# A change to a kernel

A Trainium2 kernel in raw Bass. Each change is traced through the code before it is run; then its result is given, and at the end why.

## The inputs

From the reference program:

~~~python
kernel_name = 'mk_xattn_ffn_d1_seqx_r8_ae4e09'
~~~

The reference program's inputs, by name, type and shape:

~~~text
x: float32 [8, 128, 128]
ctx_1024: float32 [8, 128, 128]
L0_xattn_wq: float32 [128, 128]
L0_xattn_bq: float32 [128]
L0_xattn_wk: float32 [128, 128]
L0_xattn_bk: float32 [128]
L0_xattn_wv: float32 [128, 128]
L0_xattn_bv: float32 [128]
L0_xattn_wo: float32 [128, 128]
L0_xattn_bo: float32 [128]
L0_ffn_norm_scale: float32 [128]
L0_ffn_gate_w: float32 [32, 128]
L0_ffn_gate_b: float32 [32]
L0_ffn_w1: float32 [32, 256, 128]
L0_ffn_b1: float32 [32, 256]
L0_ffn_w2: float32 [32, 128, 128]
L0_ffn_b2: float32 [32, 128]
~~~

## The kernel

This version passes the check below. Parts that the changes do not touch are left out, as marked.

~~~python
from contextlib import ExitStack
import numpy as np
import concourse.bass as bass
from concourse import mybir
F32 = mybir.dt.float32
BF16 = mybir.dt.bfloat16
I32 = mybir.dt.int32
U32 = mybir.dt.uint32
ALU = mybir.AluOpType
ACT = mybir.ActivationFunctionType
AX = mybir.AxisListType
P = 128
B = 8
D = 128
H = 16
DK = D // H
G = 4
HP = H // 2
E = 32
K = 4
FF = 128
TOK = B * P
TILES = 64
PAIRS = TILES // 2
ACT_ROWS = 2
U = 4
ROW = D + 4
LIMIT = 7.0
ALPHA = 1.702
EPS = 1e-5
C_ID, C_TRI, C_IOTA, C_BASE, C_CODE, C_P, C_DUMMY, C_STEP = 0, 128, 256, 288, 320, 352, 353, 417
C_PAIR = C_STEP + B
C_END = C_PAIR + 1
NB = 3 * D
# ... lines 35 to 48 left out
def build(nc, x, ctxT, wqT, wkvT, small_b, woT, bo, scale, gateT, gate_b, w1T, w2T, b12, consts, out):
    ctx = ExitStack()
    def sb(name, shape, dt=F32):
        return ctx.enter_context(nc.sbuf_tensor(name, shape, dt))
    def sem(name):
        return ctx.enter_context(nc.semaphore(name))
    with ctx:
        routed = nc.dram_tensor("routed", (E * TOK, ROW), F32, kind="Internal").ap()
        returned = nc.dram_tensor("returned", (K * TOK + TILES * P, D), F32, kind="Internal").ap()
        bias_d = nc.dram_tensor("bias_parts", (3, P * 96), BF16, kind="Internal").ap()
# ... lines 59 to 107 left out
        on = sb("on", [P, D])
# ... lines 109 to 112 left out
        ve2 = sb("ve2", [P, 1])
        rs2 = sb("rs2", [P, 1])
        xr = sb("xr", [P, B, D])
        st3 = sb("st3", [P, B, 6])
# ... lines 117 to 120 left out
        c3 = sb("c3", [P, B])
        tmp = sb("tmp", [P, D])
        rows = sb("rows", [P, 2, K, ROW])
        tT = sb("tT", [P, P])
        top = sb("top", [P, 8])
# ... lines 126 to 136 left out
        pos = sb("pos", [P, 2, K], U32)
# ... lines 138 to 173 left out
        scores = [ctx.enter_context(nc.psum_tensor(f"scores{i}", [P, 1024], F32)) for i in range(2)]
        bank = [scores[0][:, 0:512], scores[0][:, 512:1024], scores[1][:, 0:512], scores[1][:, 512:1024]]
        bank += [ctx.enter_context(nc.psum_tensor(f"bank{i}", [P, 512], F32))[:, :] for i in range(4, 8)]
# ... lines 177 to 240 left out
        ve2_done = sem("ve2_done")
        rs2_done = sem("rs2_done")
        tmp_done = sem("tmp_done")
        code_set = sem("code_set")
        t_done = sem("t_done")
        tT_mm = sem("tT_mm")
        tT_done = sem("tT_done")
# ... lines 248 to 257 left out
        plhot_done = sem("plhot_done")
        pos_done = sem("pos_done")
# ... lines 260 to 270 left out
        sent = [sem("sent0"), sem("sent1")]
        sent_rows = [sem("sent_rows0"), sem("sent_rows1")]
        cnt_mm = sem("cnt_mm")
        plan_step = sem("plan_step")
# ... lines 275 to 302 left out
        def steps(fn, engine):
            fn(0, 0, True, False, False, True)
            fn(0, 1, True, True, False, True)
            with engine.Fori(1, B // 2 - 1) as n:
                fn(n, 0, True, True, True, True)
                fn(n, 1, True, True, True, True)
            fn(B // 2 - 1, 0, True, True, True, True)
            fn(B // 2 - 1, 1, True, True, True, False)
            fn(B // 2, 0, False, True, True, False)
            fn(B // 2, 1, False, False, True, False)
        def pair_steps(fn, engine):
            for i in range(U):
                fn(0, i, True, True, i >= 2, i >= 3)
            for i in range(U):
                fn(1, i, True, True, True, True)
            with engine.Fori(2, PAIRS // U - 1) as n:
                for i in range(U):
                    fn(n, i, True, True, True, True)
            for i in range(U):
                fn(PAIRS // U - 1, i, i < U - 1, True, True, True)
            for i in range(3):
                fn(PAIRS // U, i, False, False, i < 2, True)
        def from_slot(n, i, q):
            return not isinstance(n, int) or U * n + i >= q
        def table(engine, kind, row, start, count, top):
            _, vals = nc.values_load_multi_w_load_instructions(
                tab[0:1, row, bass.ds(start, count)], engines=(kind,), min_val=0, max_val=top,
                skip_runtime_bounds_check_because="the plan clamps the expert to E-1 and the row to the expert's")
            return list(vals)
        def weighted_sum(engine, bs):
            engine.wait_ge(w_done, 1)
            engine.wait_ge(xr_done, B)
            for k in range(K):
                for b in bs:
                    if k:
                        engine.wait_ge(acc_done[b], k)
                    else:
                        engine.wait_ge(fin_ld[b], 16)
                    engine.scalar_tensor_tensor(out=acc[:, b, :], in0=fin[:, b, k, :], scalar=w_all[:, b, k:k + 1],
                                                in1=acc[:, b, :] if k else xr[:, b, :],
                                                op0=ALU.mult, op1=ALU.add).then_inc(acc_done[b], 1)
        @block.sync
        def _(sp):
# ... lines 346 to 349 left out
            sp.dma_start(x_sb[:, 4:8, :], x_rows[:, 4:8]).then_inc(x_ld[1], 16)
            sp.dma_start(cst[:, :], consts).then_inc(cst_ld, 16)
            sp.dma_start(wkv_sb[:, :], wkvT).then_inc(wqkv_ld, 16)
            sp.dma_start(wq_sb[:, :], wqT).then_inc(wqkv_ld, 16)
            sp.dma_start(cT_all[:, 0:2, :], ctx_rows[:, 0:2]).then_inc(c_ld[0], 16)
            sp.wait_ge(ssplit, 5)
            sp.dma_start(small_rows[:, :], sb_part[0:1, :, :]).then_inc(sbias_out, 16)
            sp.dma_start(cT_all[:, 2:8, :], ctx_rows[:, 2:8]).then_inc(c_ld[1], 16)
            sp.dma_start(wo_sb[:, :], woT).then_inc(wo_ld, 16)
            sp.dma_start(gate_sb[:, :], gateT).then_inc(wo_ld, 16)
            sp.dma_start(b_sb[:, :], b12).then_inc(bias_ld, 16)
            sp.wait_ge(zero_set, 1)
            sp.dma_start(routed.rearrange("(e r) c -> r e c", e=E)[0:P],
                         zeros[:, None, :].to_broadcast([P, E, ROW])).then_inc(filled, 16)
            sp.wait_ge(c_ld[1], 16)
            sp.wait_ge(yT_done, 2)
            def load_row(r):
                sp.dma_start(yc[:, r % 2, 0, :], yT_all[:, r, :]).then_inc(yc_ld[r % 2], 16)
                sp.dma_start(yc[:, r % 2, 1, :], cT_all[:, r, :]).then_inc(yc_ld[r % 2], 16)
            def count_sent(r):
                sp.wait_ge(sent[r % 2], 16 * K * (r // 2 + 1))
                sp.sem_inc(sent_rows[r % 2], 1)
            load_row(3)
            load_row(4)
            for b in range(B):
                if b in (5, 6):
                    sp.wait_ge(proj_mm, b - 1)
                    load_row(b)
                    count_sent(b - 5)
                e0, e1 = b * E // B, (b + 1) * E // B
                sp.dma_start(w1_sb[:, e0:e1, :], w1T[:, e0:e1, :]).then_inc(ffw_ld, 16)
                sp.dma_start(w2_sb[:, e0:e1, :], w2T[:, e0:e1, :]).then_inc(ffw_ld, 16)
                if b == 3:
                    sp.wait_ge(bsplit, 5)
                    sp.dma_start(bias_d[:, 0:P * 64].rearrange("r (p c) -> p r c", p=P), b_part[:, :, 0:64]).then_inc(bias_out, 16)
                    sp.dma_start(bias_d[:, P * 64:].rearrange("r (p c) -> p r c", p=P), b_part[:, :, 64:96]).then_inc(bias_out, 16)
                if b == B - 1:
                    sp.wait_ge(bias_out, 32)
                    sp.dma_start(bias_rows[:, :], bias_d).then_inc(bias_out, 16)
            for r in range(2, B - 2):
                count_sent(r)
            sp.wait_ge(tab_done, 1)
            for par in range(2):
                sp.wait_ge(sent[par], 16 * K * (B // 2))
            def load_pairs(n, again):
                for i in range(U):
                    if i % 2 == 0:
                        r = table(sp, mybir.EngineType.SP, 1, 2 * U * n + 2 * i, 4, E * TOK - P)
                    if again:
                        sp.wait_ge(xtT_mm, U * n + i - U + 1)
                        sp.wait_ge(code_done, U * n + i - U + 1)
                    for h in range(2):
                        sp.dma_start(xt[:, i, h, :], routed[bass.ds(r[2 * (i % 2) + h], P), :]).then_inc(xt_ld[i], 16)
            load_pairs(0, False)
            with sp.Fori(1, PAIRS // U) as n:
                load_pairs(n, True)
            for i in range(U):
                sp.wait_ge(back[i], 32 * (PAIRS // U))
            order = (2, 0, 3, 1, 4, 5, 6, 7)
            for b in order:
                src = returned[0:K * TOK, :].rearrange("(k b p) d -> b p k d", k=K, p=P)
                sp.dma_start(fin[:, b, :, :], src[b]).then_inc(fin_ld[b], 16)
            for b in (2, 3, 4, 0, 1, 5, 6, 7):
                sp.wait_ge(acc_done[b], K)
                sp.dma_start(out[b * P:(b + 1) * P, :], acc[:, b, :]).then_inc(out_st, 16)
            sp.wait_ge(out_st, 16 * B)
        @block.gpsimd
        def _(pool):
            pool.memset(zeros[:, :], 0.0).then_inc(zero_set, 1)
            pool.memset(half_neg[:, :], -0.5).then_inc(pool_set, 1)
            pool.memset(v_ext[:, :, :, :], 0.0).then_inc(pool_set, 1)
            pool.memset(mx_part[:, :, :], 0.0).then_inc(pool_set, 1)
            pool.memset(rows[:, :, :, :], 0.0).then_inc(pool_set, 1)
            pool.memset(m_sum[:, :], 0.0).then_inc(msum_done, 1)
            for par in range(2):
                pool.sem_inc(sent_rows[par], 1)
            pool.wait_ge(pool_set, 4)
            pool.memset(v_ext[:, :, :, DK:DK + 1], 1.0).then_inc(pool_set, 1)
            for h in range(2):
                pool.wait_ge(ve1_done, h + 1)
                pool.tensor_tensor(rs1[:, 4 * h:4 * h + 4], ve1[:, 4 * h:4 * h + 4], half_neg[:, 0:4],
                                   ALU.pow).then_inc(rs1_done, 1)
            pool.wait_ge(x_ld[0], 16)
            pool.wait_ge(x_ld[1], 16)
            pool.wait_ge(ln_ld, 48)
            pool.tensor_tensor(xbo[:, :, :], x_sb[:, :, :], bo_sb[:, None, :].to_broadcast([P, B, D]),
                               ALU.add).then_inc(xbo_done, 1)
            def scatter(par, ks):
                for k in ks:
                    pool.indirect_dma_start(
                        out=routed, out_offset=bass.IndirectOffsetOnAxis(ap=pos[:, par, k:k + 1], axis=0),
                        in_=rows[:, par, k, :], in_offset=None).then_inc(sent[par], 16)
            def step(n, par, a, b, c, p):
                t = 2 * n + par
                if c:
                    pool.wait_ge(sent_rows[par], n)
                    pool.sem_inc(pool_turn, 1)
                    code = cst[:, bass.ds(C_CODE + K * (t - 2), K)]
                    pool.tensor_copy(rows[:, par, :, D], code).then_inc(code_set, 1)
                    pool.wait_ge(rank_mm, t - 1)
                    pool.tensor_tensor(m_sum[:, :], m_sum[:, :], m_bf[:, :], ALU.add).then_inc(msum_done, 1)
                    pool.wait_ge(code_set, t - 1)
                    pool.wait_ge(pos_done, t - 1)
                    pool.wait_ge(filled, 16)
                    pool.sem_inc(pool_turn, 1)
                    scatter(par, (0, 1))
                if b:
                    pool.wait_ge(ve2_done, t)
                    pool.tensor_tensor(rs2[:, :], ve2[:, :], half_neg[:, 0:1], ALU.pow).then_inc(rs2_done, 1)
                if c:
                    scatter(par, (2, 3))
            steps(step, pool)
            def pstep(n, i, xin, work, mid, end):
                if end:
                    q, buf = U * n + i, (i + 1) % U
                    pool.wait_ge(ysb_done, q - 2)
                    pool.wait_ge(dest_done, q - 2)
                    pool.sem_inc(pool_turn, 1)
                    for h in range(2):
                        pool.indirect_dma_start(
                            out=returned,
                            out_offset=bass.IndirectOffsetOnAxis(ap=dest[:, buf, h:h + 1], axis=0),
                            in_=y_sb[:, buf, h, :], in_offset=None).then_inc(back[buf], 16)
            pair_steps(pstep, pool)
            pool.wait_ge(ve3_done, 1)
            pool.tensor_tensor(rs3[:, :], ve3[:, :], half_neg[:, :], ALU.pow).then_inc(rs3_done, 1)
            pool.wait_ge(xr_done, B)
            for b in range(ACT_ROWS):
                pool.wait_ge(weighed, b + 1)
                pool.tensor_tensor(half_sum[:, b, :, :], weighed_sb[:, b, 0:2, :], weighed_sb[:, b, 2:4, :],
                                   ALU.add).then_inc(half_sum_done, 1)
            for b in range(ACT_ROWS):
                pool.wait_ge(half_sum_done, b + 1)
                pool.tensor_tensor(part_sum[:, b, :], half_sum[:, b, 0, :], half_sum[:, b, 1, :],
                                   ALU.add).then_inc(part_sum_done, 1)
            for b in range(ACT_ROWS):
                pool.wait_ge(part_sum_done, b + 1)
                pool.tensor_tensor(acc[:, b, :], part_sum[:, b, :], xr[:, b, :], ALU.add).then_inc(acc_done[b], K)
        @block.scalar
        def _(act):
            act.dma_start(bo_sb[:, :], bo.to_broadcast([P, D])).then_inc(ln_ld, 16)
            act.dma_start(sc_sb[:, :], scale.to_broadcast([P, D])).then_inc(ln_ld, 16)
            act.dma_start(gb_sb[:, :], gate_b.to_broadcast([P, E])).then_inc(ln_ld, 16)
            def copy(dst, src):
                return act.activation(dst, src, ACT.Copy)
            for h in range(2):
                act.wait_ge(yT_mm, h + 1)
                copy(yT_all[:, 4 * h:4 * h + 4, :], bank[h]).then_inc(yT_done, 1)
            def project_out(r, par):
                act.wait_ge(proj_mm, r + 1)
                kq = bank[6][:, 0:2 * D].rearrange("p (i h d) -> p i h d", i=2, h=H)
                copy(parts[:, 1, :, 0:7:3, :], kq[:, 1, :, None, :].to_broadcast([P, H, 3, DK]))
                copy(parts[:, 0, :, 0:3, :], kq[:, 0, :, None, :].to_broadcast([P, H, 3, DK])).then_inc(p1_done, 1)
                copy(v_ext[:, par, :, 0:DK],
                     bank[6][:, 2 * D:3 * D].rearrange("p (h d) -> p h d", h=H)).then_inc(v_done, 1)
            def exp_half(half, t):
                act.wait_ge(st_mm[half], t)
                act.activation(pT[:, half, :, :, :], scores[half][:, :].rearrange("p (j i s) -> p j i s", j=2, i=HP // 2),
                               ACT.Exp, scale=float(DK) ** -0.5).then_inc(exp_done[half], 1)
            def step(n, par, a, b, c, p):
                t = 2 * n + par
                if b:
                    act.wait_ge(m_turn_mm, t)
                    copy(mT_sb[:, :], m_turned).then_inc(mT_done, 1)
                if a:
                    act.wait_ge(k_mm, t + 1)
                    copy(qk_sb[:, par, 1, :, :], turned[0].rearrange("p (i s) -> p i s", i=HP)).then_inc(k_done, 1)
                if c:
                    act.wait_ge(tT_mm, t - 1)
                    copy(tT[:, :], bank[6][:, 0:P]).then_inc(tT_done, 1)
                if b:
                    exp_half(0, t)
                    exp_half(1, t)
                    act.wait_ge(pv_mm, t)
                    copy(oT[:, :, :], bank[7]).then_inc(oT_done, 1)
                if p:
                    project_out(t + 1, 1 - par)
                if b:
                    act.wait_ge(onT_mm, t)
                    copy(onT[:, :], bank[5][:, 0:P]).then_inc(onT_done, 1)
            act.wait_ge(pool_set, 5)
            project_out(0, 0)
            steps(step, act)
            act.wait_ge(wsub_done, 1)
            act.activation(ew[:, :, :], ew[:, :, :], ACT.Exp).then_inc(ew_done, 1)
            act.activation(table_ahead[:, :], half_neg[:, 0:1], ACT.Sigmoid)
            def pstep(n, i, xin, work, mid, end):
                q, par = U * n + i, i % 2
                if xin:
                    act.wait_ge(xtT_mm, q + 2)
                    copy(xtT[:, 1 - par, :, :], bank[5 - par][:, 0:2 * P]).then_inc(xtT_done, 1)
                if mid:
                    act.wait_ge(hidT_mm, q - 1)
                    copy(hidT[:, par, :, :], bank[6 + par][:, 0:2 * P]).then_inc(hidT_done, 1)
                if end:
                    buf = (i + 1) % U
                    act.wait_ge(y_mm, q - 2)
                    if from_slot(n, i, U + 3):
                        act.wait_ge(back[buf], 32 * (n if i == U - 1 else n - 1))
                    copy(y_sb[:, buf, :, :], bank[3 - par][:, 0:2 * D]).then_inc(ysb_done, 1)
                if work:
                    act.wait_ge(glu_done, q + 1)
                    act.activation(sg[:, par, :, :], glu[:, par, :, :], ACT.Sigmoid, scale=ALPHA).then_inc(sg_done, 1)
            act.wait_ge(xtT_mm, 1)
            copy(xtT[:, 0, :, :], bank[4][:, 0:2 * P]).then_inc(xtT_done, 1)
            pair_steps(pstep, act)
            act.wait_ge(w_done, 1)
            for b in range(ACT_ROWS):
                act.wait_ge(fin_ld[b], 16)
                for k in range(K):
                    ins = act.activation(weighed_sb[:, b, k, :], fin[:, b, k, :], ACT.Copy, scale=w_all[:, b, k:k + 1])
                ins.then_inc(weighed, 1)
        @block.tensor
        def _(pe):
            def busy(k):
                for _ in range(k):
                    pe.matmul(bank[7], ones_bf[:, :], ones_bf[:, None, :].to_broadcast([P, 4, P]), start=True, stop=True)
            pe.wait_ge(const_set, 1)
            busy(20)
            pe.wait_ge(cst_ld, 16)
            for b in range(B):
                if b % 4 == 0:
                    pe.wait_ge(y_done, b + 4)
                ins = pe.transpose(bank[b // 4][:, (b % 4) * P:(b % 4 + 1) * P], y_all[:, b, :], ident)
                if b % 4 == 3:
                    ins.then_inc(yT_mm, 1)
            def project(n, r, par):
                if isinstance(n, int):
                    yT, cT = yT_all[:, r, :], cT_all[:, r, :]
                else:
                    pe.wait_ge(yc_ld[par], 32 * n)
                    yT, cT = yc[:, par, 0, :], yc[:, par, 1, :]
                pe.matmul(bank[6][:, D:3 * D], ones_bf[0:3, :], small_rows[:, D:3 * D], start=True, stop=False)
                pe.matmul(bank[6][:, D:3 * D], cT, wkv_sb[:, :], start=False, stop=True)
                pe.matmul(bank[6][:, 0:D], ones_bf[0:3, :], small_rows[:, 0:D], start=True, stop=False)
                pe.matmul(bank[6][:, 0:D], yT, wq_sb[:, :], start=False, stop=True).then_inc(proj_mm, 1)
            def turn_parts(par_bank, which):
                for i in range(HP):
                    src = parts[:, which, 2 * i:2 * i + 2, :, :].rearrange("p h s d -> p (h s d)")
                    ins = pe.transpose(turned[par_bank][:, i * P:(i + 1) * P], src, id_bf[:, :])
                return ins
            def split_head(par, which, i, jj):
                return qk_sb[64 * jj:64 * jj + 64, par, which, i, :]
            def scores_half(half, par):
                for l in range(HP // 2):
                    for jj in range(2):
                        i = HP // 2 * half + l
                        ins = pe.matmul(scores[half][:, 512 * jj + P * l:512 * jj + P * l + P],
                                        split_head(par, 0, i, jj), split_head(par, 1, i, jj), start=True, stop=True)
                ins.then_inc(s_mm[half], 1)
            def shifted_half(half, par):
                for l in range(HP // 2):
                    for jj in range(2):
                        i = HP // 2 * half + l
                        dst = scores[half][:, 512 * jj + P * l:512 * jj + P * l + P]
                        pe.matmul(dst, sel[64 * jj:64 * jj + 64, i, :], mT_sb[64 * jj:64 * jj + 64, :],
                                  start=True, stop=False)
                        ins = pe.matmul(dst, split_head(par, 1, i, jj), split_head(par, 0, i, jj),
                                        start=False, stop=True)
                ins.then_inc(st_mm[half], 1)
            def weigh_values(half, par):
                for g in range(2 * half, 2 * half + 2):
                    for j in range(G):
                        h = G * g + j
                        ins = pe.matmul(bank[7][32 * j:32 * j + 32, g * P:(g + 1) * P], v_ext[:, par, h, :],
                                        pT[:, half, h % 2, h // 2 - HP // 2 * half, :], start=True, stop=True)
                return ins
            def step(n, par, a, b, c, p):
                t = 2 * n + par
                if b:
                    pe.wait_ge(mpart_done, t)
                    pe.transpose(m_turned, mx_part[:, :, :].rearrange("p j c -> p (j c)"), id_bf[:, :]).then_inc(m_turn_mm, 1)
                if a:
                    pe.wait_ge(kpart_done, t + 1)
                    if c:
                        pe.wait_ge(on_done, t - 1)
                    turn_parts(0, 1).then_inc(k_mm, 1)
                    pe.wait_ge(qpart_done, t + 1)
# ... lines 628 to 630 left out
                if c:
                    pe.wait_ge(tmp_done, t - 1)
                    if a:
                        pe.wait_ge(r1_done, t + 1)
                        pe.wait_ge(v_done, t + 1)
                    pe.transpose(bank[6][:, 0:P], tmp[:, :], ident).then_inc(tT_mm, 1)
                if not b and a:
                    busy(4)
# ... lines 639 to 711 left out
            def turn_rows(n, i):
                pe.wait_ge(xt_ld[i], 32 * n + 32)
                for h in range(2):
                    ins = pe.transpose(bank[4 + i % 2][:, h * P:(h + 1) * P], xt[:, i, h, 0:D], ident)
                ins.then_inc(xtT_mm, 1)
# ... lines 717 to 719 left out
                def turn_next():
                    if from_slot(n, i, 1):
                        pe.wait_ge(xtT_done, q)
                    turn_rows(n if i < U - 1 else n + 1, (i + 1) % U)
# ... lines 724 to 761 left out
                    ins.then_inc(h_mm, 1)
                if not from_slot(n, i, 1):
                    turn_next()
            pe.wait_ge(ffw_ld, 16 * 2 * B)
            pe.wait_ge(bias_out, 48)
            busy(14)
            pe.wait_ge(inv_done, 1)
            turn_rows(0, 0)
            pair_steps(pstep, pe)
        @block.vector
        def _(dve):
            def split3(src, mid, dst, done):
                dve.tensor_copy(dst[:, 0, :], src).then_inc(done, 1)
                dve.wait_ge(done, 1)
                dve.tensor_tensor(mid[:, 0, :], src, dst[:, 0, :], ALU.subtract).then_inc(done, 1)
                dve.wait_ge(done, 2)
                dve.tensor_copy(dst[:, 1, :], mid[:, 0, :]).then_inc(done, 1)
                dve.wait_ge(done, 3)
                dve.tensor_tensor(mid[:, 1, :], mid[:, 0, :], dst[:, 1, :], ALU.subtract).then_inc(done, 1)
                dve.wait_ge(done, 4)
                dve.tensor_copy(dst[:, 2, :], mid[:, 1, :]).then_inc(done, 1)
            dve.memset(ones_bf[:, :], 1.0).then_inc(const_set, 1)
            dve.wait_ge(sbias_ld, 16)
            split3(sb_row[:, :], sb_res, sb_part, ssplit)
            for h in range(2):
                dve.wait_ge(x_ld[h], 16)
                for b in range(4 * h, 4 * h + 4):
                    dve.bn_stats(st1[:, b, :], x_sb[:, b, :]).then_inc(st1_done, 1)
                for b in range(4 * h, 4 * h + 4):
                    dve.wait_ge(st1_done, b + 1)
                    dve.bn_aggr(mv1[:, b, :], st1[:, b, :]).then_inc(mv1_done, 1)
                dve.wait_ge(mv1_done, 4 * h + 4)
                dve.tensor_scalar(ve1[:, 4 * h:4 * h + 4], mv1[:, 4 * h:4 * h + 4, 1], EPS, None,
                                  ALU.add).then_inc(ve1_done, 1)
            for b in range(B):
                dve.wait_ge(rs1_done, b // 4 + 1)
                dve.tensor_scalar(y_all[:, b, :], x_sb[:, b, :], mv1[:, b, 0:1], rs1[:, b:b + 1],
                                  ALU.subtract, ALU.mult).then_inc(y_done, 1)
            dve.wait_ge(cst_ld, 16)
            dve.tensor_copy(id_bf[:, :], ident).then_inc(const_set, 1)
            dve.tensor_copy(tri_bf[:, :], cst[:, C_TRI:C_TRI + P]).then_inc(const_set, 1)
            dve.tensor_scalar(sel[:, :, :], cst[:, C_IOTA:C_IOTA + HP, None].to_broadcast([P, HP, P]),
                              cst[:, C_PAIR:C_PAIR + 1], None, ALU.is_equal).then_inc(const_set, 1)
            dve.memset(ones_f[:, :], 1.0).then_inc(const_set, 1)
            dve.memset(ones_e[:, :], 1.0).then_inc(const_set, 1)
            dve.wait_ge(pool_set, 5)
            dve.wait_ge(xbo_done, 1)
            dve.wait_ge(ln_ld, 48)
            dve.wait_ge(bias_ld, 16)
            def second_part(which, slots):
                dve.tensor_copy(parts[:, which, :, slots, :],
                                res[:, which, :, None, :].to_broadcast([P, H, 3, DK])).then_inc(p2_done, 1)
            def third_part(which, second, slots, done):
                dve.tensor_tensor(parts[:, which, :, slots, :], res[:, which, :, None, :].to_broadcast([P, H, 2, DK]),
                                  parts[:, which, :, second, :], ALU.subtract).then_inc(done, 1)
            def row_max(half):
                return dve.tensor_reduce(mx[:, :, HP // 2 * half:HP // 2 * (half + 1)],
                                         scores[half][:, :].rearrange("p (j i t) -> p j i t", j=2, i=HP // 2),
                                         AX.X, ALU.max).then_inc(max_done, 1)
            def step(n, par, a, b, c, p):
                t = 2 * n + par
                if b:
                    dve.wait_ge(max_done, 2 * t)
                    dve.tensor_scalar(mx_part[:, :, 0:HP], mx[:, :, :], -1.0, None, ALU.mult).then_inc(neg_done, 1)
                if a:
                    dve.wait_ge(v_done, t + 1)
                    dve.tensor_tensor(res[:, :, :, :], bank[6][:, 0:2 * D].rearrange("p (i h d) -> p i h d", i=2, h=H),
                                      parts[:, :, :, 0, :], ALU.subtract).then_inc(r1_done, 1)
                if b:
                    dve.wait_ge(neg_done, t)
                    dve.scalar_tensor_tensor(out=mx_res[:, :, :], in0=mx[:, :, :], scalar=-1.0,
                                             in1=mx_part[:, :, 0:HP], op0=ALU.mult, op1=ALU.subtract).then_inc(mres_done, 1)
                if a:
                    dve.wait_ge(r1_done, t + 1)
                    second_part(1, slice(1, 8, 3))
                if b:
                    dve.wait_ge(mres_done, t)
                    dve.tensor_copy(mx_part[:, :, HP:2 * HP], mx_res[:, :, :]).then_inc(mhi_done, 1)
                if c:
                    dve.wait_ge(wo_mm, t - 1)
                    dve.tensor_tensor(x2[:, bass.ds(t - 2, 1), :], bank[5][:, P:P + D], xbo[:, bass.ds(t - 2, 1), :],
                                      ALU.add).then_inc(x2_done, 1)
                if b:
                    dve.wait_ge(mhi_done, t)
                    dve.tensor_tensor(mx_part[:, :, 2 * HP:3 * HP], mx_res[:, :, :], mx_part[:, :, HP:2 * HP],
                                      ALU.subtract).then_inc(mpart_done, 1)
                if a:
                    second_part(0, slice(3, 6))
                    dve.wait_ge(p2_done, 2 * t + 1)
                if c:
                    dve.wait_ge(x2_done, t - 1)
                if a:
                    third_part(1, slice(1, 5, 3), slice(2, 6, 3), kpart_done)
                if c:
                    dve.bn_stats(st2[:, :], x2[:, bass.ds(t - 2, 1), :]).then_inc(st2_done, 1)
                    dve.wait_ge(st2_done, t - 1)
                if a:
                    dve.wait_ge(p2_done, 2 * t + 2)
                    third_part(0, slice(3, 5), slice(6, 8), qpart_done)
                if c:
                    dve.bn_aggr(mv2[:, :], st2[:, :]).then_inc(mv2_done, 1)
                    dve.wait_ge(mv2_done, t - 1)
                    dve.tensor_scalar(ve2[:, :], mv2[:, 1:2], 1.0 + EPS, EPS * EPS, ALU.mult, ALU.add).then_inc(ve2_done, 1)
                    dve.scalar_tensor_tensor(out=tmp[:, :], in0=x2[:, bass.ds(t - 2, 1), :], scalar=mv2[:, 0:1],
                                             in1=sc_sb[:, :], op0=ALU.subtract, op1=ALU.mult).then_inc(tmp_done, 1)
                if a:
                    dve.wait_ge(q_mm, t + 1)
                    dve.tensor_copy(qk_sb[:, par, 0, :, :], turned[1].rearrange("p (i s) -> p i s", i=HP)).then_inc(q_done, 1)
                if not b and not c:
                    split3(b_sb[:, :], b_res, b_part, bsplit)
                if c:
                    dve.wait_ge(tmp_done, t - 1)
                    dve.wait_ge(rs2_done, t - 1)
                    dve.wait_ge(sent_rows[par], n)
                    dve.tensor_scalar(rows[:, par, :, 0:D], tmp[:, None, :].to_broadcast([P, K, D]), rs2[:, 0:1], None,
                                      ALU.mult).then_inc(t_done, 1)
                    dve.wait_ge(gate_mm, t - 1)
                    dve.scalar_tensor_tensor(out=g_sb[:, :], in0=g_ps, scalar=rs2[:, 0:1], in1=gb_sb[:, :],
                                             op0=ALU.mult, op1=ALU.add).then_inc(g_done, 1)
                    dve.wait_ge(g_done, t - 1)
                    dve.sem_inc(dve_turn, 1)
                    dve.max(top[:, :], g_sb[:, :]).then_inc(top_done, 1)
                    dve.wait_ge(top_done, t - 1)
                    dve.tensor_copy(top_all[:, bass.ds(t - 2, 1), :], top[:, 0:K]).then_inc(keep_done, 1)
                    dve.max_index(topi[:, :], top[:, :], g_sb[:, :]).then_inc(topi_done, 1)
                    dve.wait_ge(topi_done, t - 1)
                    dve.tensor_tensor(hot[:, :, :], cst[:, None, C_IOTA:C_IOTA + E].to_broadcast([P, K, E]),
                                      topi[:, 0:K, None].to_broadcast([P, K, E]), ALU.is_equal).then_inc(hot_done, 1)
                    dve.wait_ge(hot_done, t - 1)
                    dve.wait_ge(msum_done, t - 1)
                    with nc.allow_low_precision(reason="sums of at most four zeros and ones are exact"):
                        dve.tensor_reduce(m_bf[:, :], hot[:, :, :].rearrange("p k e -> p e k"), AX.X,
                                          ALU.add).then_inc(m_done, 1)
                if a:
                    dve.wait_ge(s_mm[0], t + 1)
                    if b:
                        dve.wait_ge(mres_done, t)
                    row_max(0)
                if c:
                    dve.wait_ge(rank_mm, t - 1)
                    dve.tensor_tensor(place[:, :], rank_ps, cst[:, C_BASE:C_BASE + E], ALU.add).then_inc(place_done, 1)
                if a:
                    dve.wait_ge(s_mm[1], t + 1)
                    row_max(1)
                if c:
                    dve.wait_ge(place_done, t - 1)
                    dve.tensor_tensor(pl_hot[:, :, :], hot[:, :, :], place[:, None, :].to_broadcast([P, K, E]),
                                      ALU.mult).then_inc(plhot_done, 1)
                if b:
                    o16 = bank[4].rearrange("p (h d) -> p h d", h=H)
                    dve.wait_ge(o_mm, t)
                    dve.reciprocal(rden[:, :, :], o16[:, :, DK:DK + 1]).then_inc(rden_done, 1)
                if c:
                    dve.wait_ge(plhot_done, t - 1)
                    with nc.allow_low_precision(reason="row numbers below 2**15 are exact"):
                        dve.tensor_reduce(pos[:, par, :], pl_hot[:, :, :], AX.X, ALU.add).then_inc(pos_done, 1)
                if b:
                    dve.wait_ge(rden_done, t)
                    dve.tensor_tensor(on[:, :].rearrange("p (h d) -> p h d", h=H), o16[:, :, 0:DK],
                                      rden[:, :, :].to_broadcast([P, H, DK]), ALU.mult).then_inc(on_done, 1)
            steps(step, dve)
            dve.wait_ge(keep_done, B)
            dve.tensor_tensor(ew[:, :, :], top_all[:, :, :], top_all[:, :, 0:1].to_broadcast([P, B, K]),
                              ALU.subtract).then_inc(wsub_done, 1)
            dve.wait_ge(cnt_mm, 1)
            dve.tensor_copy(cnt[:, :], bank[7][0:TILES, 0:E]).then_inc(plan_step, 1)
            dve.wait_ge(plan_step, 1)
            dve.tensor_tensor(over[:, :, :], cnt[:, :, None].to_broadcast([TILES, E, B]),
                              cst[0:TILES, None, C_STEP:C_STEP + B].to_broadcast([TILES, E, B]),
                              ALU.is_gt).then_inc(plan_step, 1)
            dve.wait_ge(plan_step, 2)
            dve.tensor_reduce(nt[:, :], over[:, :, :], AX.X, ALU.add).then_inc(plan_step, 1)
            dve.wait_ge(plan_step, 3)
            dve.tensor_tensor_scan(incl[:, :], ones_e[:, :], nt[:, :], 0.0, ALU.mult, ALU.add).then_inc(plan_step, 1)
            dve.wait_ge(plan_step, 4)
            dve.tensor_tensor(excl[:, :], incl[:, :], nt[:, :], ALU.subtract).then_inc(plan_step, 1)
            dve.tensor_scalar(past[:, :], incl[:, :], cst[0:TILES, C_P:C_P + 1], None, ALU.is_le).then_inc(plan_step, 1)
            dve.wait_ge(plan_step, 6)
            dve.tensor_reduce(ecol[:, :], past[:, :], AX.X, ALU.add).then_inc(plan_step, 1)
            dve.wait_ge(plan_step, 7)
            dve.tensor_scalar(plan[:, 0:1], ecol[:, :], float(E - 1), None, ALU.min).then_inc(plan_step, 1)
            dve.wait_ge(plan_step, 8)
            dve.tensor_scalar(e_hot[:, :], cst[0:TILES, C_IOTA:C_IOTA + E], plan[:, 0:1], None,
                              ALU.is_equal).then_inc(plan_step, 1)
            dve.wait_ge(plan_step, 9)
            dve.tensor_tensor_reduce(out=junk[:, 0, :], in0=e_hot[:, :], in1=excl[:, :], scale=1.0, scalar=0.0,
                                     op0=ALU.mult, op1=ALU.add, accum_out=base_i[:, :]).then_inc(plan_step, 1)
            dve.tensor_tensor_reduce(out=junk[:, 1, :], in0=e_hot[:, :], in1=cnt[:, :], scale=1.0, scalar=0.0,
                                     op0=ALU.mult, op1=ALU.add, accum_out=cnt_i[:, :]).then_inc(plan_step, 1)
            dve.wait_ge(plan_step, 11)
            dve.tensor_scalar(a_i[:, :], base_i[:, :], cst[0:TILES, C_P:C_P + 1], -float(P), ALU.subtract,
                              ALU.mult).then_inc(plan_step, 1)
            dve.tensor_scalar(m_i[:, :], cnt_i[:, :], -float(P), 0.0, ALU.add, ALU.max).then_inc(plan_step, 1)
            dve.wait_ge(plan_step, 13)
            dve.tensor_tensor(r0_i[:, :], a_i[:, :], m_i[:, :], ALU.min).then_inc(plan_step, 1)
            dve.wait_ge(plan_step, 14)
            dve.scalar_tensor_tensor(out=plan[:, 1:2], in0=plan[:, 0:1], scalar=float(TOK), in1=r0_i[:, :],
                                     op0=ALU.mult, op1=ALU.add).then_inc(plan_step, 1)
            dve.tensor_tensor(plan[:, 2:3], a_i[:, :], r0_i[:, :], ALU.subtract).then_inc(plan_step, 1)
            dve.tensor_tensor(plan[:, 3:4], cnt_i[:, :], r0_i[:, :], ALU.subtract).then_inc(plan_step, 1)
            dve.wait_ge(plan_step, 17)
            dve.tensor_tensor(diag[:, :, :], cst[0:TILES, None, C_ID:C_ID + TILES].to_broadcast([TILES, 4, TILES]),
                              plan[:, :, None].to_broadcast([TILES, 4, TILES]), ALU.mult).then_inc(diag_done, 1)
            dve.wait_ge(plan_mm, 1)
            dve.tensor_copy(tab[:, :, :], bank[6][0:1, 0:2 * TILES].rearrange("p (a i) -> p a i", a=2)).then_inc(tab_done, 1)
            dve.tensor_scalar(inv[:, 0, :], bank[6][:, 2 * TILES:3 * TILES], cst[:, C_P:C_P + 1], None, ALU.is_gt)
            dve.tensor_scalar(inv[:, 1, :], bank[6][:, 3 * TILES:4 * TILES], cst[:, C_P:C_P + 1], None,
                              ALU.is_le).then_inc(inv_done, 1)
            dve.wait_ge(inv_done, 1)
            dve.tensor_tensor(inv[:, 2, :], inv[:, 0, :], inv[:, 1, :], ALU.max).then_inc(inv_done, 1)
            dve.wait_ge(inv_done, 2)
            dve.tensor_tensor(aside[:, :], inv[:, 2, :], cst[:, C_DUMMY:C_DUMMY + TILES], ALU.mult).then_inc(aside_done, 1)
            dve.wait_ge(aside_done, 1)
            def pstep(n, i, xin, work, mid, end):
                q, par = U * n + i, i % 2
                if end:
                    buf = (i + 1) % U
                    if from_slot(n, i, U + 3):
                        dve.wait_ge(back[buf], 32 * (n if i == U - 1 else n - 1))
                    dve.wait_ge(code_done, q - 2)
                    dve.sem_inc(dve_turn, 1)
                    dve.tensor_copy(dest[:, buf, :], dest_all[:, bass.ds(2 * U * n + 2 * i - 6, 2)]).then_inc(dest_done, 1)
                if work:
                    hb = bank[par][:, :].rearrange("p (i f) -> p i f", i=2)
                    dve.wait_ge(xt_ld[i], 32 * n + 32)
                    dve.tensor_tensor(dest_all[:, bass.ds(2 * U * n + 2 * i, 2)], xt[:, i, :, D],
                                      aside[:, bass.ds(2 * U * n + 2 * i, 2)], ALU.max).then_inc(code_done, 1)
                    dve.wait_ge(h_mm, q + 1)
                    dve.tensor_scalar(glu[:, par, :, :], hb[:, :, 0:FF], LIMIT, None, ALU.min).then_inc(glu_done, 1)
                    dve.tensor_scalar(lin[:, par, :, :], hb[:, :, FF:2 * FF], LIMIT, -LIMIT, ALU.min,
                                      ALU.max).then_inc(lin_done, 1)
                    dve.wait_ge(sg_done, q + 1)
                    dve.tensor_tensor(gs[:, par, :, :], glu[:, par, :, :], sg[:, par, :, :], ALU.mult).then_inc(gs_done, 1)
                    dve.wait_ge(gs_done, q + 1)
                    if from_slot(n, i, 2):
                        dve.wait_ge(hidT_mm, q - 1)
                    dve.scalar_tensor_tensor(out=hid[:, par, :, :], in0=lin[:, par, :, :], scalar=1.0,
                                             in1=gs[:, par, :, :], op0=ALU.add, op1=ALU.mult).then_inc(hid_done, 1)
            pair_steps(pstep, dve)
            for b in range(B):
                dve.bn_stats(st3[:, b, :], x2[:, b, :]).then_inc(st3_done, 1)
            for b in range(B):
                dve.wait_ge(st3_done, b + 1)
                dve.bn_aggr(mv3[:, b, :], st3[:, b, :]).then_inc(mv3_done, 1)
            dve.wait_ge(mv3_done, B)
            dve.tensor_scalar(ve3[:, :], mv3[:, :, 1], EPS, None, ALU.add).then_inc(ve3_done, 1)
            dve.wait_ge(ew_done, 1)
            dve.tensor_reduce(sw[:, :], ew[:, :, :], AX.X, ALU.add).then_inc(sw_done, 1)
            dve.wait_ge(sw_done, 1)
            dve.reciprocal(rsw[:, :], sw[:, :]).then_inc(rsw_done, 1)
            dve.wait_ge(rsw_done, 1)
            dve.tensor_tensor(w_all[:, :, :], ew[:, :, :], rsw[:, :, None].to_broadcast([P, B, K]),
                              ALU.mult).then_inc(w_done, 1)
            dve.wait_ge(rs3_done, 1)
            dve.tensor_scalar(a3[:, :], rs3[:, :], 1.0, None, ALU.add).then_inc(a3_done, 1)
            dve.tensor_tensor(c3[:, :], mv3[:, :, 0], rs3[:, :], ALU.mult).then_inc(a3_done, 1)
            dve.wait_ge(a3_done, 2)
            for b in range(B):
                dve.tensor_scalar(xr[:, b, :], x2[:, b, :], a3[:, b:b + 1], c3[:, b:b + 1],
                                  ALU.mult, ALU.subtract).then_inc(xr_done, 1)
            for bs in ([2, 3], [4, 5], [6, 7]):
                weighted_sum(dve, bs)
def kernel(x, ctx_1024, L0_xattn_wq, L0_xattn_bq, L0_xattn_wk, L0_xattn_bk, L0_xattn_wv, L0_xattn_bv,
# ... lines 1025 to 1031 left out
    arrays = {
# ... lines 1033 to 1037 left out
        "woT": np.asarray(L0_xattn_wo).T, "bo": np.asarray(L0_xattn_bo).reshape(1, D),
        "scale": np.asarray(L0_ffn_norm_scale).reshape(1, D),
        "gateT": np.asarray(L0_ffn_gate_w).T, "gate_b": np.asarray(L0_ffn_gate_b).reshape(1, E),
        "w1T": w1.transpose(3, 0, 2, 1).reshape(D, E, 2 * FF),
# ... lines 1042 to 1047 left out
    args = {k: nc.dram_tensor(f"in_{k}", v.shape, mybir.dt.from_np(v.dtype), kind="ExternalInput").ap()
            for k, v in arrays.items()}
    out = nc.dram_tensor("out_0", (TOK, D), F32, kind="ExternalOutput").ap()
# ... lines 1051 to 1054 left out
~~~

## The check

Each version is built for the chip and then run in the instruction-level simulator with its race detector on. The run must end, and the outputs must be finite and agree with the reference within bounds. A version can fail by a data race, a semaphore race, a deadlock, NaN or inf, wrong values, a read of memory that it has not written, or a refusal by the build. The simulator fills memory that was never written with NaN and refuses most reads of bytes that still belong to an earlier tile. The race detector takes semaphore waits and drains, with what follows from them, as order. Queue order serves between TensorE's matmuls and transposes, except in the row-tile case below; on another engine it does not order a compute instruction's write after an earlier compute instruction's read, whatever the distance. It also counts as data races, when nothing orders them, two engines on one PSUM bank and 32-partition quadrant, reads included; two matmuls from different row tiles of one tiling mode into one bank and quadrant; and two Pool instructions in which different Q7 cores both read or both write the same 16 partitions, the cores being counted from each operand's start partition. A wait on an engine's compute instruction covers its earlier compute instructions. Most reads of SBUF or PSUM bytes last written under another tensor's name are refused, padding included.

## Change 1, to the kernel above

~~~diff
--- before.py
+++ after.py
@@ -449,6 +449,7 @@
                     pool.wait_ge(rank_mm, t - 1)
                     pool.tensor_tensor(m_sum[:, :], m_sum[:, :], m_bf[:, :], ALU.add).then_inc(msum_done, 1)
                     pool.wait_ge(code_set, t - 1)
+                    pool.wait_ge(t_done, t - 1)
                     pool.wait_ge(pos_done, t - 1)
                     pool.wait_ge(filled, 16)
                     pool.sem_inc(pool_turn, 1)
@@ -522,6 +523,11 @@
                     exp_half(1, t)
                     act.wait_ge(pv_mm, t)
                     copy(oT[:, :, :], bank[7]).then_inc(oT_done, 1)
+                if c:
+                    act.wait_ge(rs2_done, t - 1)
+                    act.wait_ge(sent_rows[par], n)
+                    act.activation(rows[:, par, :, 0:D], tmp[:, None, :].to_broadcast([P, K, D]), ACT.Copy,
+                                   scale=rs2[:, 0:1]).then_inc(t_done, 1)
                 if p:
                     project_out(t + 1, 1 - par)
                 if b:
@@ -861,6 +867,7 @@
                 if c:
                     dve.bn_aggr(mv2[:, :], st2[:, :]).then_inc(mv2_done, 1)
                     dve.wait_ge(mv2_done, t - 1)
+                    dve.wait_ge(t_done, t - 2)
                     dve.tensor_scalar(ve2[:, :], mv2[:, 1:2], 1.0 + EPS, EPS * EPS, ALU.mult, ALU.add).then_inc(ve2_done, 1)
                     dve.scalar_tensor_tensor(out=tmp[:, :], in0=x2[:, bass.ds(t - 2, 1), :], scalar=mv2[:, 0:1],
                                              in1=sc_sb[:, :], op0=ALU.subtract, op1=ALU.mult).then_inc(tmp_done, 1)
@@ -872,9 +879,6 @@
                 if c:
                     dve.wait_ge(tmp_done, t - 1)
                     dve.wait_ge(rs2_done, t - 1)
-                    dve.wait_ge(sent_rows[par], n)
-                    dve.tensor_scalar(rows[:, par, :, 0:D], tmp[:, None, :].to_broadcast([P, K, D]), rs2[:, 0:1], None,
-                                      ALU.mult).then_inc(t_done, 1)
                     dve.wait_ge(gate_mm, t - 1)
                     dve.scalar_tensor_tensor(out=g_sb[:, :], in0=g_ps, scalar=rs2[:, 0:1], in1=gb_sb[:, :],
                                              op0=ALU.mult, op1=ALU.add).then_inc(g_done, 1)
@@ -913,6 +917,7 @@
                     dve.reciprocal(rden[:, :, :], o16[:, :, DK:DK + 1]).then_inc(rden_done, 1)
                 if c:
                     dve.wait_ge(plhot_done, t - 1)
+                    dve.wait_ge(sent_rows[par], n)
                     with nc.allow_low_precision(reason="row numbers below 2**15 are exact"):
                         dve.tensor_reduce(pos[:, par, :], pl_hot[:, :, :], AX.X, ALU.add).then_inc(pos_done, 1)
                 if b:
~~~

### Trace

1. The diff by hunk.
 - Pool `step`, `c`: adds `pool.wait_ge(t_done, t - 1)` ahead of `scatter(par, (0, 1))`.
 - ACT `step`: a new `c` block after `oT`. It waits on `rs2_done` and `sent_rows[par]`, reads `tmp` and `rs2`, writes `rows[:, par, :, 0:D]` and increments `t_done`.
 - DVE: adds `dve.wait_ge(t_done, t - 2)` before `ve2` and `tmp` are written.
 - DVE: removes the `rows` write, its `t_done` increment and its `sent_rows` wait.
 - DVE: puts `dve.wait_ge(sent_rows[par], n)` before the `pos` reduction.

2. Operand legality. The output is fp32 `[128, 4, 128]` with row pitch 132; the input is `tmp` with a zero-stride middle dim; the scale is `[P, 1]` fp32. All are in SBUF. The Trainium skill's ScalarE page gives `func(scale * in + bias)` with the scale allowed per partition. The passing `weighed_sb` line uses the same form, `ACT.Copy, scale=w_all[...]`. The value is still `tmp * rs2`.

3. Is `tmp` complete when ACT reads it? `rs2_done` alone is not enough, because DVE issues `tmp` after `ve2`. Earlier in the same ACT step stands `act.wait_ge(tT_mm, t - 1)`, and PE issues that transpose only after `pe.wait_ge(tmp_done, t - 1)`. At t=2 that is `tmp_done` 1; at t=9 it is 8. The write precedes the read.

4. Is `rs2` the right value? Pool step t writes the t-th value and ACT step t wants the (t-1)-th. ACT waits `rs2_done >= t-1`. The t-th write follows `pool.wait_ge(ve2_done, t)`, which comes from DVE step t+1 after its `t_done >= t-1`, the ACT step t read. Pool's own new `t_done` wait in step t orders it too. DVE's read for `g_sb` precedes `pos_done` t-1, which Pool awaits before that write.

5. Can DVE overwrite `tmp` under ACT? In DVE step t the wait is `t_done >= t-2`. ACT step t-1 makes the count exactly t-2. At t=2 the wait is 0 and nothing has been read; at t=5 it is 3, made by ACT step 4; at t=9 it is 7, made by ACT step 8. The PE read of `tmp` is followed by the tT copy and, as before, by `gate_mm`, whose matmul lines are left out but not altered.

6. Who else touches `rows`? Pool's memset is among the five `pool_set` increments, and ACT waits for 5 before its steps. Pool's code copy writes column 128 only, disjoint from 0:128. The scatter that last read the slot is covered by `sent_rows[par] >= n`: n=1 is met by Pool's initial `sem_inc`; n=2 needs `count_sent(par)`, that is `sent` at 64, all four scatters; n=4 needs `count_sent(4)` or `(5)`, with `sent` at 192. SP counts r=0..5, so each parity reaches 1+3=4. On the reader side, Pool's `t_done >= t-1` now precedes all four scatters.

7. `pos` lost its earlier `sent_rows` cover on DVE. The moved wait stands directly before the reduction that writes `pos[:, par, :]`, so the earlier scatters reading those offsets are finished. The lines between (`g_sb`, `top`, `top_all`, `topi`, `hot`, `m_bf`, `mx`, `place`, `pl_hot`, `rden`) write nothing that a scatter reads.

8. Is there a cycle? ACT step t needs `rs2_done` t-1 from Pool step t-1. That needs `t_done` t-2 (ACT step t-1), `pos_done` t-2 (DVE step t-1) and `ve2_done` t-1 (DVE step t). DVE step t reaches `ve2` after `v_done` t+1, given by `project_out(t)` in ACT step t-1, and after `wo_mm` t-1. ACT step t already needed that part of DVE through `tT_mm`, so the new block adds no later PE or DVE work. DVE's wait for ACT step t-1 also looks one step back.

9. The `sent_rows` chain: ACT step 4 needs Pool step 2's scatters, which need `ve2_done` 2 in DVE step 3, whose `v_done` 4 is ACT step 2's. SP's `proj_mm` 4 is row 3, projected at step 2. ACT step 5 needs Pool step 3, `ve2_done` 3 in DVE step 4, `v_done` 5 from ACT step 3; `load_row(6)` stands before `count_sent(1)`. At the end ACT step 9 needs Pool step 7, thus `ve2_done` 7 in DVE step 8, thus `t_done` 6 from ACT step 7. Each of these chains ends at an earlier step.

10. Semaphores: in the printed lines only ACT now increments `t_done`, eight times, t=2..9. `sent_rows` keeps its increments; SP's first one follows scatters issued after Pool's initial increment, so no wait is met by a different one. Part of PE `step` is left out; no printed PE line waits on `t_done`.

11. Weighing: no fault was found. The riskiest access is ACT's read of `tmp` against DVE's next write, closed by `dve.wait_ge(t_done, t - 2)`, with arrival closed by `act.wait_ge(tT_mm, t - 1)`. The forecast is a pass, with the unseen PE lines as the remaining doubt.

Verdict before the run: it passes the check (chance of passing: 91 in 100).

### Result

The version passed the check. It also gave the right result on a Trainium2 chip.

## Why change 1 passed

A near version failed with a data race:

~~~text
RaceCondition: Single-core race (core 0)
WRITE(pos) without proper synchronization with prior op READ(pos) that updates sent0 to 16, but this WRITE only waited on sent0 >= 0.
Prior Instruction I-350 :  PL DMACopy out=[dt.float32@routed_set:[[132, 32768], [1, 132]]] in=[dt.float32@rows_set:[[1056, 128], [1, 132]], dt.uint32@pos_set:[[8, 128], [1, 1]], R[Pool_last_index_348]] queue=qPoolDynamic mode=Copy oob_is_err=True cce_op=AluOpType.bypass single_packet=False ant_dge_precooked=False  update:S[sent0]+=16
[cut]
~~~

From that version to this one:

~~~diff
--- before.py
+++ after.py
@@ -918,4 +918,5 @@
                 if c:
                     dve.wait_ge(plhot_done, t - 1)
+                    dve.wait_ge(sent_rows[par], n)
                     with nc.allow_low_precision(reason="row numbers below 2**15 are exact"):
                         dve.tensor_reduce(pos[:, par, :], pl_hot[:, :, :], AX.X, ALU.add).then_inc(pos_done, 1)
~~~

The fragile place is `pos[:, par, :]`. Pool's scatters read it as offsets. In the passing kernel DVE's `dve.wait_ge(sent_rows[par], n)` before the `rows` write also covered the later `pos` reduction on the same engine. The change moves that write to ACT, whose own `sent_rows` wait does not hold DVE: before the reduction in step 4 DVE has awaited `t_done` only up to 2, made by ACT step 3.

The near version lacked the wait, and its message fits. I-350 reads `pos` and raises `sent0` to 16, so it is likely the k=0 scatter of step 2. The unprinted WRITE(pos) is likely DVE's reduction at step 4, slot 0 again, having "only waited on sent0 >= 0".

With the wait restored, step 4 needs `sent_rows[0]` at 2: Pool's initial increment plus `count_sent(0)`, which waits for `sent[0]` at 64, all four scatters. The rule comes from the message and the check: a compute instruction's write after a DMA's read needs that DMA's completion. The Trainium skill's DMA page likewise takes the full semaphore count as the completion signal.

The trace in hindsight. The forecast was right. Step 7 decided it: it saw that `pos` lost its earlier cover on DVE and that the moved wait before the reduction restores it; the near run confirms that this wait is needed. Step 11 ranked `tmp` as the riskiest access, while the near failure was on `pos`. Step 9's "row 3, projected at step 2" rests on left-out PE lines, and step 5's `gate_mm` partly does. The pass settles the doubt in steps 10 and 11 about unseen PE lines for this check, and the chip run gave the right result.

To carry over. When a write moves to another engine and takes its semaphore wait with it, check which later writes on the old engine that wait also covered, here the offsets that pending indirect DMAs still read.
